# A change to a kernel

A Trainium2 kernel in raw Bass. Each change is traced through the code before it is run; then its result is given, and at the end why.

## The inputs

From the reference program:

~~~python
kernel_name = 'mk_seq_preln_d1_jaxref_r4_aff5db'
_drawn_inputs = setup_inputs
def setup_inputs(seed: int=0):
    np.random.seed(seed)
    _w = jnp.asarray
    def _L0_attn_setup():
        import jax, jax.numpy as jnp
        import numpy as np
        WINDOW = 16
        B, S, E, H = (2, 512, 256, 16)
        HD = E // H
        def _blocked_mask(seq_len: int) -> jnp.ndarray:
            i = jnp.arange(seq_len)[:, None]
            j = jnp.arange(seq_len)[None, :]
            return (j <= i) & (j >= i - WINDOW)
        key = jax.random.key(seed)
        k1, k2, k3, k4, k5, k6 = jax.random.split(key, 6)
        input_embeddings = jax.random.normal(k1, (B, S, E), dtype=jnp.float32)
        token_ids = jax.random.randint(k2, (B, S), 0, 8000, dtype=jnp.int64)
        in_proj_weight = jax.random.normal(k3, (3 * E, E), dtype=jnp.float32) * 0.02
        in_proj_bias = jax.random.normal(k4, (3 * E,), dtype=jnp.float32) * 0.02
        out_proj_weight = jax.random.normal(k5, (E, E), dtype=jnp.float32) * 0.02
        out_proj_bias = jax.random.normal(k6, (E,), dtype=jnp.float32) * 0.02
        return {'input_embeddings': input_embeddings, 'token_ids': token_ids, 'in_proj_weight': in_proj_weight, 'in_proj_bias': in_proj_bias, 'out_proj_weight': out_proj_weight, 'out_proj_bias': out_proj_bias}
    _L0_attn_in = _L0_attn_setup()
    def _L0_ffn_setup():
        import jax, jax.numpy as jnp
        import numpy as np
        D_MODEL = 256
        key = jax.random.key(seed)
        k_x, k_w, k_a1, k_a2 = jax.random.split(key, 4)
        x = jax.random.normal(k_x, (4, 512, D_MODEL), dtype=jnp.float32)
        weight = jax.random.normal(k_w, (D_MODEL, D_MODEL), dtype=jnp.float32) * 0.02
        aux_weight1 = jax.random.normal(k_a1, (D_MODEL, D_MODEL), dtype=jnp.float32) * 0.02
        aux_weight2 = jax.random.normal(k_a2, (D_MODEL, D_MODEL), dtype=jnp.float32) * 0.02
        bias = jnp.zeros((D_MODEL,), dtype=jnp.float32)
        return {'x': x, 'weight': weight, 'aux_weight1': aux_weight1, 'aux_weight2': aux_weight2, 'bias': bias}
    _L0_ffn_in = _L0_ffn_setup()
    _d = {'L0_attn_input_embeddings': _L0_attn_in['input_embeddings'], 'L0_attn_token_ids': _L0_attn_in['token_ids'], 'L0_attn_in_proj_weight': _L0_attn_in['in_proj_weight'], 'L0_attn_in_proj_bias': _L0_attn_in['in_proj_bias'], 'L0_attn_out_proj_weight': _L0_attn_in['out_proj_weight'], 'L0_attn_out_proj_bias': _L0_attn_in['out_proj_bias'], 'L0_ffn_weight': _L0_ffn_in['weight'], 'L0_ffn_aux_weight1': _L0_ffn_in['aux_weight1'], 'L0_ffn_aux_weight2': _L0_ffn_in['aux_weight2'], 'L0_ffn_bias': _L0_ffn_in['bias']}
    _x0 = _d['L0_attn_input_embeddings']
    _d['L0_attn_input_embeddings'] = jax.random.normal(jax.random.fold_in(jax.random.key(seed), 1), (4, 2048, 256), dtype=_x0.dtype)
    del _x0
    return _d
def setup_inputs(seed=0):
    import zlib
    import numpy as np
    out = dict(_drawn_inputs(seed))
    spreads = {'L0_ffn_bias': (0.0, 2.0)}
    factors = {'L0_attn_in_proj_weight': 8.0,
     'L0_attn_in_proj_bias': 8.0,
     'L0_attn_out_proj_weight': 8.0,
     'L0_attn_out_proj_bias': 12.593,
     'L0_ffn_weight': 8.0,
     'L0_ffn_aux_weight1': 8.0,
     'L0_ffn_aux_weight2': 8.0}
    for name, (base, spread) in spreads.items():
        noise = np.random.default_rng([zlib.crc32(name.encode()), seed]).standard_normal(out[name].shape)
        drawn = base * np.exp(spread * noise) if base else spread * noise
        out[name] = jnp.asarray(drawn.astype(out[name].dtype))
    for name, factor in factors.items():
        out[name] = (out[name] * factor).astype(out[name].dtype)
    return out
~~~

## The kernel

This version passes the check below. Parts that the changes do not touch are left out, as marked.

~~~python
from contextlib import ExitStack
import concourse.bass as bass
from concourse import mybir
F32 = mybir.dt.float32
BF16 = mybir.dt.bfloat16
F16 = mybir.dt.float16
I32 = mybir.dt.int32
ALU = mybir.AluOpType
ACT = mybir.ActivationFunctionType
AX = mybir.AxisListType
P = 128
BATCH, SEQ, EMB, HEADS = 4, 2048, 256, 16
HD = EMB // HEADS
WINDOW = 16
EPS = 1e-5
CHUNK = 512
CPB = SEQ // CHUNK
NCH = BATCH * CPB
TPC = CHUNK // P
HALVES = EMB // P
KBS = SEQ // P
HG = 4
# ... lines 23 to 27 left out
CONTRACT = DOT + PARTS
FAST_Q = (0, 0, 1)
FAST_K = (0, 1, 0)
FAST_DOT = len(FAST_Q) * HD
FAST_ROWS = FAST_DOT + 1
HALF_P = P // 2
PASS_HEADS = HEADS // HALVES
QUADS = PASS_HEADS // 2
KEYS = HALF_P
KBLOCKS = SEQ // KEYS
KPC = CHUNK // KEYS
V_COLS = HD + 1
V_ROW = HALVES * HG * V_COLS
# ... lines 41 to 44 left out
GUARD_K = 4096.0
# ... lines 46 to 55 left out
def carry(eng, passed):
    eng.sem_inc(passed, 1)
# ... lines 58 to 64 stand in the diff
    k_exact = nc.dram_tensor("k_exact", (PAIRS, PARTS, P, SEQ), BF16, kind="Internal").ap()
    row_guards = nc.dram_tensor("row_guards", (PAIRS, PARTS, HEADS // HALVES, SEQ), BF16, kind="Internal").ap()
    v_ones = nc.dram_tensor("v_ones", (PAIRS, 2, P, KBS, HG * 2 * HD), F32, kind="Internal").ap()
    context = nc.dram_tensor("context", (PAIRS, P, SEQ), F32, kind="Internal").ap()
    with ExitStack() as ctx:
        def sb(name, shape, dt=F32):
            return ctx.enter_context(nc.sbuf_tensor(name, shape, dt))
        def sem(name):
            return ctx.enter_context(nc.semaphore(name))
        keep = {
            "ident": sb("ident", [P, P]),
            "w_qkv": sb("w_qkv", [P, HALVES, 3 * EMB]),
            "w_o": sb("w_o", [P, HALVES, EMB]),
            "w_ffn": sb("w_ffn", [P, HALVES, EMB]),
            "bias_qk": sb("bias_qk", [P, 2 * HALVES]),
            "bias_v": sb("bias_v", [P, P]),
            "bias_o": sb("bias_o", [P, EMB]),
            "bias_f": sb("bias_f", [P, EMB]),
            "minus_half": sb("minus_half", [P, TPC]),
            "half_power": sb("half_power", [HEADS, 1]),
            "eps": sb("eps", [P, TPC]),
            "head_of": sb("head_of", [P, HALVES, HEADS], BF16),
# ... lines 87 to 92 left out
        with ExitStack() as fast:
            def fast_sb(name, shape, dt=F32):
                return fast.enter_context(nc.sbuf_tensor(name, shape, dt))
            lay = {
# ... lines 97 to 107 stand in the diff
def load_queries(sp, lay, step, hg, q_parts):
    b, qc = divmod(step, CPB)
    for e in range(2):
        for r in range(len(FAST_Q)):
            rows = slice(e * HALF_P + r * HD, e * HALF_P + (r + 1) * HD)
# ... lines 113 to 133 stand in the diff
        def bank(name, shape):
            return ctx.enter_context(nc.psum_tensor(name, shape, F32))
        def sem(name):
# ... lines 137 to 146 stand in the diff
        var_eps = sb("var_eps", [P, TPC])
        rstd = sb("rstd", [P, TPC])
# ... lines 149 to 151 left out
        squares = sb("squares", [P, 4, CHUNK], BF16)
        parts = sb("parts", [P, 2, 4, 2, CHUNK], F16)
        qk_sq = sb("qk_sq", [HEADS, 2, CPB])
        qk_max = sb("qk_max", [HEADS, 2])
# ... lines 156 to 175 stand in the diff
        eps_added = sem("eps_added")
        rstd_done = sem("rstd_done")
        xn_done = sem("xn_done")
        turned = sem("turned")
        turn_copied = sem("turn_copied")
        qk_ready = sem("qk_ready")
        qk_copied = sem("qk_copied")
        squared = sem("squared")
# ... lines 184 to 187 left out
        v_copied = sem("v_copied")
        norms_ready = sem("norms_ready")
        norms_copied = sem("norms_copied")
        max_done = sem("max_done")
        product_done = sem("product_done")
        worst_done = sem("worst_done")
# ... lines 194 to 272 stand in the diff
                pool.affine_select(out=half, in_=half, compare_op=ALU.is_ge, fill=1.0, base=0,
                                   pattern=[[1, FAST_BAND]], channel_multiplier=-1).then_inc(consts, 1)
                pool.wait_ge(consts, 9 + 2 * side)
                pool.affine_select(out=half, in_=half, compare_op=ALU.is_ge, fill=1.0, base=WINDOW,
                                   pattern=[[-1, FAST_BAND]], channel_multiplier=1).then_inc(consts, 1)
                pool.wait_ge(consts, 10 + 2 * side)
            pool.wait_ge(max_done, 2)
            pool.tensor_tensor(product[:], qk_max[:, 0:1], qk_max[:, 1:2], ALU.mult).then_inc(product_done, 1)
# ... lines 281 to 287 stand in the diff
                               ALU.add).then_inc(shift_done, 1)
        @block.vector
        def _(dve):
            def normalise_a(c):
                dve.wait_ge(x_in[c], 16)
                if c:
                    dve.wait_ge(rstd_done, c)
# ... lines 295 to 315 left out
            def step(c):
                par = c % 2
                dve.wait_ge(parts_out[par], c // 2 * 64)
                more = c < CPB - 1
                if more:
                    normalise_a(c + 1)
                split(c, 0)
                if more:
# ... lines 324 to 330 stand in the diff
                        vs[:, at:at + 4 * V_ROW].rearrange("p (k n d) -> p k n d", k=4, d=V_COLS)[:, :, :, 0:HD],
# ... lines 332 to 357 stand in the diff
        def _(act):
# ... lines 359 to 383 left out
        def _(pe):
            def turn(c, half):
                for t in range(TPC):
# ... lines 387 to 407 stand in the diff
                pe.wait_ge(turn_copied, c * 2 + 2)
                for j in range(4):
                    if c:
                        pe.wait_ge(squared, c * 4 + j - 3)
                    for k in range(HALVES):
                        last = pe.matmul(ps_qk[:, j], w_qkv[:, k, j * P:(j + 1) * P], xt[:, par, k],
                                         start=(k == 0), stop=(k == HALVES - 1))
                    last.then_inc(qk_ready, 1)
                if more:
                    pe.wait_ge(xn_done, c + 2)
                    turn(c + 1, 0)
                if c:
                    pe.wait_ge(norms_copied, c * 2)
# ... lines 421 to 426 stand in the diff
                        for side in range(2):
                            last = pe.matmul(ps_v[side * HALF_P:(side + 1) * HALF_P, kb],
                                             xt[:, par, k, kb * KEYS:(kb + 1) * KEYS],
                                             w_qkv[:, k, 2 * EMB + side * P:2 * EMB + (side + 1) * P],
# ... lines 431 to 444 stand in the diff
    return [(KPC * qc + 2 * KPC + i) % KBLOCKS for i in range(KBLOCKS)]
def masked_columns(qc, kb):
# ... lines 447 to 453 stand in the diff
        def bank(name, shape):
            return ctx.enter_context(nc.psum_tensor(name, shape, F32))
        def sem(name):
            return ctx.enter_context(nc.semaphore(name))
        ident, w_qkv, bias_qk, head_of = keep["ident"], keep["w_qkv"], keep["bias_qk"], keep["head_of"]
        qs, ks = lay["qs"], lay["ks"]
# ... lines 460 to 462 left out
        inverse = sb("inverse", [P, HALVES, CHUNK])
# ... lines 464 to 470 left out
        squares = sb("s_squares", [P, 4, CHUNK], BF16)
        parts = sb("s_parts", [P, 4, 2, CHUNK], F16)
        x2 = sb("s_x2", [P, TPC, EMB])
        f_xn = sb("s_f_xn", [P, TPC, EMB])
        f_xt = sb("s_f_xt", [P, HALVES, CHUNK])
        pre = sb("s_pre", [P, TPC, EMB])
        stats = sb("s_stats", [P, TPC, 6])
        mean_var = sb("s_mean_var", [P, TPC, 2])
        var_eps = sb("s_var_eps", [P, TPC])
        rstd = sb("s_rstd", [P, TPC])
# ... lines 481 to 484 left out
        qk_sq = sb("s_qk_sq", [HEADS, 2, CPB])
        qk_max = sb("s_qk_max", [HEADS, 2])
# ... lines 487 to 493 stand in the diff
        over = sb("s_over", [HEADS, 3, BATCH])
        over_any = sb("s_over_any", [HEADS, 1])
        scores = bank("scores", [P, HG, CHUNK])
        outs = bank("outs", [P, 2, CHUNK])
        spare = [bank("spare0", [P, CHUNK]), bank("spare1", [P, CHUNK])]
# ... lines 499 to 510 left out
        inverse_in = sem("inverse_in")
# ... lines 512 to 514 left out
        stats_done = sem("s_stats_done")
        eps_added = sem("s_eps_added")
        rstd_done = sem("s_rstd_done")
        xn_done = sem("s_xn_done")
        turned = sem("s_turned")
        turn_copied = sem("s_turn_copied")
        qk_ready = sem("s_qk_ready")
        qk_copied = sem("s_qk_copied")
        high_done = sem("s_high_done")
        low_done = sem("s_low_done")
        squared = sem("s_squared")
        v_ready = sem("s_v_ready")
        v_copied = sem("s_v_copied")
        norms_ready = sem("s_norms_ready")
        norms_copied = sem("s_norms_copied")
        max_done = sem("s_max_done")
        product_done = sem("s_product_done")
        worst_done = sem("s_worst_done")
# ... lines 533 to 539 stand in the diff
        y_ready = sem("s_y_ready")
# ... lines 541 to 552 left out
        stored = sem("s_stored")
# ... lines 554 to 559 stand in the diff
        def unit(u):
            step, r = divmod(u, STEP)
            b, qc = divmod(step, CPB)
            hg, i = divmod(r, KBLOCKS)
            return b, qc, hg, i, key_order(qc)[i]
# ... lines 565 to 586 left out
        def _(sp):
            def move_context(step, hg):
# ... lines 589 to 593 left out
                for side in range(2):
                    for c in range(HG):
                        rows = slice((side * HG + c) * HD, (side * HG + c + 1) * HD)
                        sp.dma_start(ctx_in[rows, hg], raw[32 * c:32 * c + HD, side]).then_inc(ctx_moved, 16)
                    heads = slice(hg * PASS_HEADS + side * HG, hg * PASS_HEADS + (side + 1) * HG)
                    sp.dma_start(row_sums[heads], raw[HD:P:32, side]).then_inc(sums_out, 16)
            def invert_sums(step):
                sp.wait_ge(sums_out, (step + 1) * 64)
# ... lines 602 to 617 stand in the diff
                dst = (q_parts, k_parts)[j // 2]
                sp.dma_start(dst[b * HALVES + j % 2, :, :, qc * CHUNK:(qc + 1) * CHUNK].rearrange("a p t -> p a t"),
                             parts[:, j]).then_inc(parts_out, 16)
# ... lines 621 to 624 left out
            def store_result(c):
                sp.wait_ge(result_done, c + 1)
                sp.dma_start(out_tiles[c], pre[:]).then_inc(stored, 16)
            def run_step(step):
                projects = step < PROJECTED
                b, qc = divmod(step, CPB)
                if step:
# ... lines 632 to 639 stand in the diff
                if projects:
# ... lines 641 to 645 left out
                if step + 1 < NCH and not qc == CPB - 1:
                    sp.wait_ge(scored, 2 * STEP * step + STEP)
                    load_queries(sp, lay, step + 1, 0, q_parts)
# ... lines 649 to 651 left out
                move_context(step, 0)
# ... lines 653 to 667 stand in the diff
            move_context(NCH - 1, 1)
# ... lines 669 to 672 left out
        def _(pool):
            bias = keep["bias_o"][:].unsqueeze(1).to_broadcast([P, TPC, EMB])
            def rsqrt(step):
                pool.wait_ge(stats_done, step + 1)
                pool.tensor_tensor(var_eps[:], mean_var[:, :, 1], keep["eps"][:], ALU.add).then_inc(eps_added, 1)
                pool.wait_ge(eps_added, step + 1)
                pool.tensor_tensor(rstd[:], var_eps[:], keep["minus_half"][:], ALU.pow).then_inc(rstd_done, 1)
# ... lines 680 to 689 left out
                pool.tensor_tensor(f_var_eps[:], f_mean_var[:, :, 1], keep["eps"][:], ALU.add).then_inc(f_eps_added, 1)
                pool.wait_ge(f_eps_added, c + 1)
                pool.tensor_tensor(f_rstd[:], f_var_eps[:], keep["minus_half"][:], ALU.pow).then_inc(f_rstd_done, 1)
# ... lines 693 to 725 left out
        def _(dve):
# ... lines 727 to 741 left out
            def invert(c):
# ... lines 743 to 749 left out
                    dve.wait_ge(inverse_out, c * 16)
# ... lines 751 to 757 stand in the diff
                for t in range(TPC):
                    dve.bn_stats(stats[:, t], xin[:, t]).then_inc(stats_step, 1)
            def mean_variance(step):
                dve.wait_ge(stats_step, step * TPC + TPC)
                if step:
                    dve.wait_ge(rstd_done, step)
# ... lines 764 to 806 left out
            def take_norms(step):
                b, qc = divmod(step, CPB)
                dve.wait_ge(norms_ready, step + 1)
                if b and qc == 0:
                    dve.wait_ge(max_done, 2 * b)
                for w in range(2):
                    dve.tensor_reduce(qk_sq[:, w, qc:qc + 1], spare[0][32 * w:32 * w + HEADS], AX.X,
                                      ALU.max).then_inc(norms_copied, 1)
            def take_maxima(b):
                dve.wait_ge(norms_copied, 2 * CPB * (b + 1))
                if b:
                    dve.wait_ge(worst_done, 2 * b)
                for w in range(2):
# ... lines 820 to 827 stand in the diff
                dve.wait_ge(y_ready, c * TPC + 2 * pair + 2)
                dve.tensor_tensor(x2[:, 2 * pair:2 * pair + 2], x2[:, 2 * pair:2 * pair + 2],
                                  spare[pair][:].rearrange("p (t e) -> p t e", t=2), ALU.add).then_inc(x2_done, 1)
# ... lines 831 to 864 left out
            def run_step(step):
# ... lines 866 to 868 left out
                for r in range(STEP):
# ... lines 870 to 890 left out
                    if projects and r == 19:
# ... lines 892 to 897 stand in the diff
                        f_statistics(f, 0)
# ... lines 899 to 984 left out
        def _(pe):
# ... lines 986 to 1001 left out
            def weigh(u):
# ... lines 1003 to 1011 left out
                vs = lay["vs"][b % 2]
                for c in range(HG):
                    at = kb * V_ROW + (hg * HG + c) * V_COLS
                    for side in range(2):
                        keys = slice(side * HALF_P, (side + 1) * HALF_P)
# ... lines 1017 to 1026 stand in the diff
                    last = pe.transpose(spare[half][:, t * P:(t + 1) * P], xin[:, t, half * P:(half + 1) * P], ident[:])
                last.then_inc(turned, 1)
            def project_qk(step, j, k):
                if k == 0:
                    if j < 2:
                        pe.wait_ge(turn_copied, step * 2 + 2)
# ... lines 1033 to 1038 stand in the diff
                if k == HALVES - 1:
                    last.then_inc(qk_ready, 1)
            def project_v(step, two):
                if two == 0:
                    pe.wait_ge(qk_copied, step * 4 + 4)
# ... lines 1044 to 1058 left out
            def sum_squares(step):
                pe.wait_ge(squared, step * 4 + 4)
                pe.wait_ge(qk_copied, step * 4 + 3)
                for j in range(4):
                    at = 32 * (j // 2)
                    last = pe.matmul(spare[0][at:at + HEADS], head_of[:, j % 2], squares[:, j],
                                     start=(j % 2 == 0), stop=(j % 2 == 1))
                last.then_inc(norms_ready, 1)
# ... lines 1067 to 1096 left out
            def run_step(step):
# ... lines 1098 to 1100 left out
                for r in range(STEP):
# ... lines 1102 to 1110 left out
                        turn(step, r - 8)
                    if projects and r in (12, 14):
# ... lines 1113 to 1118 stand in the diff
                        project_qk(step, 2, (r - 28) // 2)
                    if projects and r in (32, 33):
# ... lines 1121 to 1123 left out
                    if projects and r == 39:
                        sum_squares(step)
# ... lines 1126 to 1150 left out
        def sb(name, shape, dt=F32):
            return ctx.enter_context(nc.sbuf_tensor(name, shape, dt))
        def bank(name, shape):
            return ctx.enter_context(nc.psum_tensor(name, shape, F32))
        def sem(name):
            return ctx.enter_context(nc.semaphore(name))
        ident, w_qkv, bias_qk = keep["ident"], keep["w_qkv"], keep["bias_qk"]
# ... lines 1158 to 1160 left out
        mean_var = sb("e_mean_var", [P, TPC, 2])
        var_eps = sb("e_var_eps", [P, TPC])
        rstd = sb("e_rstd", [P, TPC])
# ... lines 1164 to 1171 left out
        ps_v = bank("e_ps_v", [P, TPC, EMB])
# ... lines 1173 to 1177 left out
        stats_done = sem("e_stats_done")
        eps_added = sem("e_eps_added")
        rstd_done = sem("e_rstd_done")
        xn_done = sem("e_xn_done")
        turned = sem("e_turned")
        turn_copied = sem("e_turn_copied")
        qk_ready = sem("e_qk_ready")
        qk_copied = sem("e_qk_copied")
        v_ready = sem("e_v_ready")
        v_copied = sem("e_v_copied")
# ... lines 1188 to 1219 left out
                pool.tensor_tensor(var_eps[:], mean_var[:, :, 1], keep["eps"][:], ALU.add).then_inc(eps_added, 1)
                pool.wait_ge(eps_added, c + 1)
                pool.tensor_tensor(rstd[:], var_eps[:], keep["minus_half"][:], ALU.pow).then_inc(rstd_done, 1)
# ... lines 1223 to 1307 left out
        def sb(name, shape, dt=F32):
            return ctx.enter_context(nc.sbuf_tensor(name, shape, dt))
        def sem(name):
            return ctx.enter_context(nc.semaphore(name))
        qs = sb("g_qs", [CONTRACT, HG, SEQ], BF16)
        ks = sb("g_ks", [CONTRACT, HG, SEQ], BF16)
        vs = sb("g_vs", [P, KBS, HG, 2 * HD])
# ... lines 1315 to 1329 left out
        consts = sem("g_consts")
# ... lines 1331 to 1337 left out
        guard_out = sem("g_guard_out")
# ... lines 1339 to 1448 left out
            dve.tensor_copy(ident_bf[:], keep["ident"][:]).then_inc(consts, 1)
# ... lines 1450 to 1504 left out
        def sb(name, shape, dt=F32):
            return ctx.enter_context(nc.sbuf_tensor(name, shape, dt))
        def bank(name, shape):
            return ctx.enter_context(nc.psum_tensor(name, shape, F32))
        def sem(name):
            return ctx.enter_context(nc.semaphore(name))
        ident = keep["ident"]
# ... lines 1512 to 1515 left out
        mean_var = sb("f_mean_var", [P, TPC, 2])
        var_eps = sb("f_var_eps", [P, TPC])
        rstd = sb("f_rstd", [P, TPC])
        xn = sb("f_xn", [P, TPC, EMB])
        xt = sb("f_xt", [P, HALVES, CHUNK])
        pre = sb("pre", [P, TPC, EMB])
# ... lines 1522 to 1532 left out
        stats_done = sem("f_stats_done")
        eps_added = sem("f_eps_added")
        rstd_done = sem("f_rstd_done")
        xn_done = sem("f_xn_done")
        turned = sem("f_turned")
        turn_copied = sem("f_turn_copied")
# ... lines 1539 to 1585 left out
            def rsqrt(c, b, cc):
                pool.wait_ge(stats_done, c + 1)
                pool.tensor_tensor(var_eps[:], mean_var[:, :, 1], keep["eps"][:], ALU.add).then_inc(eps_added, 1)
                pool.wait_ge(eps_added, c + 1)
                pool.tensor_tensor(rstd[:], var_eps[:], keep["minus_half"][:], ALU.pow).then_inc(rstd_done, 1)
# ... lines 1591 to 1632 left out
                    dve.tensor_tensor(pre[:, t], ps_f[:, t], keep["bias_f"][:], ALU.add).then_inc(pre_done, 1)
# ... lines 1634 to 1729 left out
~~~

## The check

Each version is built for the chip and then run in the instruction-level simulator with its race detector on. The run must end, and the outputs must be finite and agree with the reference within bounds. A version can fail by a data race, a semaphore race, a deadlock, NaN or inf, wrong values, a read of memory that it has not written, or a refusal by the build. The simulator fills memory that was never written with NaN and refuses most reads of bytes that still belong to an earlier tile.

## Change 1, to the kernel above

~~~diff
--- before.py
+++ after.py
@@ -58,7 +58,7 @@
 def bass_preln_layer(nc, x, w_qkv_t, b_qk, b_v, b_v_sides, w_o_t, b_o, w1_t, a1_t, a2, b_f, out):
     q_parts = nc.dram_tensor("q_parts", (PAIRS, 2, P, SEQ), F16, kind="Internal").ap()
     k_parts = nc.dram_tensor("k_parts", (PAIRS, 2, P, SEQ), F16, kind="Internal").ap()
-    guards = nc.dram_tensor("guards", (BATCH, HEADS, CHUNK), F16, kind="Internal").ap()
+    guard_keys = nc.dram_tensor("guard_keys", (1, HEADS // 2, SEQ), F16, kind="Internal").ap()
     row_sums = nc.dram_tensor("row_sums", (HEADS, CHUNK), F32, kind="Internal").ap()
     row_inverse = nc.dram_tensor("row_inverse", (HEADS, CHUNK), F32, kind="Internal").ap()
     q_exact = nc.dram_tensor("q_exact", (PAIRS, PARTS, P, SEQ), BF16, kind="Internal").ap()
@@ -97,11 +97,11 @@
                 "qs": fast_sb("qs", [P, HEADS // 2, CHUNK], F16),
                 "ks": fast_sb("ks", [P, HEADS // 2, SEQ], F16),
                 "vs": [fast_sb(f"vs{i}", [P, V_SIZE]) for i in range(2)],
+                "guard": fast_sb("guard", [HEADS, CHUNK], F16),
                 "qs_in": [sem(f"qs_in{hg}") for hg in range(HALVES)],
             }
-            first_batch(nc, keep, lay, x, w_qkv_t, b_qk, b_v_sides, w_o_t, b_o, w1_t, a1_t, a2, b_f,
-                        q_parts, k_parts, guards)
-            stream(nc, keep, lay, x, q_parts, k_parts, guards, row_sums, row_inverse, out)
+            first_batch(nc, keep, lay, x, w_qkv_t, b_qk, b_v_sides, w_o_t, b_o, b_f, q_parts, k_parts, guard_keys)
+            stream(nc, keep, lay, x, w1_t, a1_t, a2, q_parts, k_parts, row_sums, row_inverse, out)
         exact_project(nc, keep, x, b_v, q_exact, k_exact, v_ones)
         exact_attend(nc, keep, q_exact, k_exact, row_guards, v_ones, context)
         exact_finish(nc, keep, x, context, out)
@@ -113,21 +113,20 @@
             src = q_parts[b * HALVES + hg, FAST_Q[r], :, qc * CHUNK:(qc + 1) * CHUNK].rearrange(
                 "(u e d) t -> e d u t", e=2, d=HD)[e]
             sp.dma_start(lay["qs"][rows, hg * QUADS:(hg + 1) * QUADS], src).then_inc(lay["qs_in"][hg], 16)
-def load_keys(sp, lay, b, hg, k_parts):
+def load_keys(sp, lay, b, hg, k_parts, tokens):
     for e in range(2):
         for r in range(len(FAST_K)):
             rows = slice(e * HALF_P + r * HD, e * HALF_P + (r + 1) * HD)
-            src = k_parts[b * HALVES + hg, FAST_K[r]].rearrange("(u e d) t -> e d u t", e=2, d=HD)[e]
-            sp.dma_start(lay["ks"][rows, hg * QUADS:(hg + 1) * QUADS], src).then_inc(lay["qs_in"][hg], 16)
-def load_guards(sp, lay, b, hg, guards):
+            src = k_parts[b * HALVES + hg, FAST_K[r], :, tokens].rearrange("(u e d) t -> e d u t", e=2, d=HD)[e]
+            sp.dma_start(lay["ks"][rows, hg * QUADS:(hg + 1) * QUADS, tokens], src).then_inc(lay["qs_in"][hg], 16)
+def load_guards(sp, lay, hg, guard):
     for e in range(2):
         row = e * HALF_P + FAST_DOT
-        src = guards[b:b + 1, hg * PASS_HEADS:(hg + 1) * PASS_HEADS].rearrange("o (u e) t -> e o u t", e=2)[e]
-        sp.dma_start(lay["qs"][row:row + 1, hg * QUADS:(hg + 1) * QUADS], src).then_inc(lay["qs_in"][hg], 16)
+        sp.dma_start(lay["qs"][row:row + 1, hg * QUADS:(hg + 1) * QUADS],
+                     guard[hg * PASS_HEADS + e:(hg + 1) * PASS_HEADS:2]).then_inc(lay["qs_in"][hg], 16)
 def loads_until(step):
-    return 16 * (6 * (step + 1) + 8 * (step // CPB + 1))
-def first_batch(nc, keep, lay, x, w_qkv_t, b_qk, b_v_sides, w_o_t, b_o, w1_t, a1_t, a2, b_f,
-                q_parts, k_parts, guards):
+    return 16 * (6 * (step + 1) + 8 * (step // CPB + 1) + 6 * (CPB - 1))
+def first_batch(nc, keep, lay, x, w_qkv_t, b_qk, b_v_sides, w_o_t, b_o, b_f, q_parts, k_parts, guard_keys):
     with ExitStack() as ctx:
         def sb(name, shape, dt=F32):
             return ctx.enter_context(nc.sbuf_tensor(name, shape, dt))
@@ -137,10 +136,7 @@
             return ctx.enter_context(nc.semaphore(name))
         ident, w_qkv, bias_qk, head_of = keep["ident"], keep["w_qkv"], keep["bias_qk"], keep["head_of"]
         vs = lay["vs"][0]
-        w1t = sb("w1t", [P, HALVES, EMB])
-        a1t = sb("a1t", [P, HALVES, EMB])
-        a2s = sb("a2s", [P, HALVES, EMB])
-        a12 = sb("a12", [P, HALVES, EMB])
+        guard_row = sb("guard_row", [HEADS // 2, SEQ], F16)
         xin = sb("xin", [P, CPB, TPC, EMB])
         stats = sb("stats", [P, TPC, 6])
         mean_var = sb("mean_var", [P, TPC, 2])
@@ -156,20 +152,17 @@
         product = sb("product", [HEADS, 1])
         bound = sb("bound", [HEADS, 1])
         shift = sb("shift", [HEADS, 1])
-        guard = sb("guard", [HEADS, CHUNK], F16)
+        guard = lay["guard"]
         ps_turn = [bank("ps_turn1", [P, CHUNK]), bank("ps_turn0", [P, CHUNK])]
         ps_norm = ps_turn[1]
         ps_qk = bank("ps_qk", [P, 4, CHUNK])
         ps_v = bank("ps_v", [P, KPC, P])
-        ps_w = ps_v[:].rearrange("p k n -> p (k n)").rearrange("p (a n) -> p a n", n=EMB)
-        ffn_in = sem("ffn_in")
         bias_qk_in = sem("bias_qk_in")
         w_qkv_in = sem("w_qkv_in")
         rest_in = sem("rest_in")
         consts = sem("consts")
         cleared = sem("cleared")
-        a12_ready = sem("a12_ready")
-        a12_copied = sem("a12_copied")
+        guard_row_out = sem("guard_row_out")
         x_in = [sem(f"x_in{cc}") for cc in range(CPB)]
         stats_step = sem("stats_step")
         stats_done = sem("stats_done")
@@ -194,79 +187,86 @@
         bound_done = sem("bound_done")
         shift_done = sem("shift_done")
         guard_done = sem("guard_done")
-        guard_out = sem("guard_out")
         parts_out = [sem("parts_out0"), sem("parts_out1")]
         x_tiles = x.rearrange("(c t p) e -> c p t e", t=TPC, p=P)
         block = ctx.enter_context(nc.Block())
         @block.sync
         def _(sp):
             sp.dma_start(xin[:, 0], x_tiles[0]).then_inc(x_in[0], 16)
-            for dst, src in ((a1t, a1_t), (a2s, a2), (w1t, w1_t)):
-                sp.dma_start(dst[:], src.rearrange("(h p) n -> p h n", p=P)).then_inc(ffn_in, 16)
+            sp.dma_start(w_qkv[:], w_qkv_t.rearrange("(h p) n -> p h n", p=P)).then_inc(w_qkv_in, 16)
             sp.dma_start(bias_qk[:], b_qk).then_inc(bias_qk_in, 16)
-            sp.dma_start(w_qkv[:], w_qkv_t.rearrange("(h p) n -> p h n", p=P)).then_inc(w_qkv_in, 16)
             for cc in range(1, CPB):
                 sp.dma_start(xin[:, cc], x_tiles[cc]).then_inc(x_in[cc], 16)
             for side in range(2):
                 sp.dma_start(keep["bias_v"][side * HALF_P:(side + 1) * HALF_P],
                              b_v_sides[side].partition_broadcast(HALF_P)).then_inc(rest_in, 16)
-            sp.dma_start(keep["w_o"][:], w_o_t.rearrange("(h p) n -> p h n", p=P)).then_inc(rest_in, 16)
-            for dst, src in ((keep["bias_o"], b_o), (keep["bias_f"], b_f)):
-                sp.dma_start(dst[:], src.partition_broadcast(P)).then_inc(rest_in, 16)
+            sp.wait_ge(cleared, 1)
+            sp.dma_start(guard_keys[0], guard_row[:]).then_inc(guard_row_out, 16)
+            sp.wait_ge(guard_row_out, 16)
+            for e in range(2):
+                row = e * HALF_P + FAST_DOT
+                sp.dma_start(lay["ks"][row:row + 1], guard_keys).then_inc(rest_in, 16)
+            def load_chunk(cc):
+                sp.wait_ge(parts_out[cc % 2], (cc // 2 + 1) * 64)
+                for hg in range(HALVES):
+                    if cc == 0:
+                        load_queries(sp, lay, 0, hg, q_parts)
+                    load_keys(sp, lay, 0, hg, k_parts, slice(cc * CHUNK, (cc + 1) * CHUNK))
             for cc in range(CPB):
                 for j in range(4):
                     sp.wait_ge(low_done, cc * 4 + j + 1)
                     dst = (q_parts, k_parts)[j // 2]
                     sp.dma_start(dst[j % 2, :, :, cc * CHUNK:(cc + 1) * CHUNK].rearrange("a p t -> p a t"),
                                  parts[:, cc % 2, j]).then_inc(parts_out[cc % 2], 16)
-            for par in range(2):
-                sp.wait_ge(parts_out[par], CPB // 2 * 64)
+                if cc:
+                    load_chunk(cc - 1)
+            load_chunk(CPB - 1)
+            sp.wait_ge(guard_done, 1)
             for hg in range(HALVES):
-                load_queries(sp, lay, 0, hg, q_parts)
-                load_keys(sp, lay, 0, hg, k_parts)
-            sp.wait_ge(guard_done, 1)
-            sp.dma_start(guards[0], guard[:]).then_inc(guard_out, 16)
-            sp.wait_ge(guard_out, 16)
-            for hg in range(HALVES):
-                load_guards(sp, lay, 0, hg, guards)
-            sp.wait_ge(rest_in, 5 * 16)
+                load_guards(sp, lay, hg, guard)
+            sp.dma_start(keep["w_o"][:], w_o_t.rearrange("(h p) n -> p h n", p=P)).then_inc(rest_in, 16)
+            for dst, src in ((keep["bias_o"], b_o), (keep["bias_f"], b_f)):
+                sp.dma_start(dst[:], src.partition_broadcast(P)).then_inc(rest_in, 16)
+            sp.wait_ge(rest_in, 7 * 16)
         @block.gpsimd
         def _(pool):
-            pool.memset(ident[:], 0.0).then_inc(consts, 1)
-            pool.memset(head_of[:], 1.0).then_inc(consts, 1)
             pool.memset(keep["minus_half"][:], -0.5).then_inc(consts, 1)
             pool.memset(keep["eps"][:], EPS).then_inc(consts, 1)
-            pool.wait_ge(consts, 4)
+            pool.memset(ident[:], 0.0).then_inc(consts, 1)
+            pool.wait_ge(consts, 3)
             pool.affine_select(out=ident[:], in_=ident[:], compare_op=ALU.not_equal, fill=1.0, base=0,
                                pattern=[[-1, P]], channel_multiplier=1).then_inc(consts, 1)
+            def rsqrt(c):
+                pool.wait_ge(stats_done, c + 1)
+                pool.tensor_tensor(var_eps[:], mean_var[:, :, 1], keep["eps"][:], ALU.add).then_inc(eps_added, 1)
+                pool.wait_ge(eps_added, c + 1)
+                pool.tensor_tensor(rstd[:], var_eps[:], keep["minus_half"][:], ALU.pow).then_inc(rstd_done, 1)
+            def set_ones(buffer, count):
+                columns = lay["vs"][buffer][:, 0:KBLOCKS * V_ROW].rearrange("p (n d) -> p n d", d=V_COLS)
+                pool.memset(columns[:, :, HD:V_COLS], 1.0).then_inc(cleared, 1)
+                pool.memset(lay["vs"][buffer][:, KBLOCKS * V_ROW:], 1.0).then_inc(cleared, 1)
+                pool.wait_ge(cleared, count + 2)
+            rsqrt(0)
+            pool.wait_ge(consts, 4)
+            pool.wait_ge(rstd_done, 1)
+            pool.memset(guard_row[:], GUARD_K).then_inc(cleared, 1)
+            pool.wait_ge(cleared, 1)
+            pool.memset(head_of[:], 1.0).then_inc(consts, 1)
+            pool.wait_ge(consts, 5)
             pool.affine_select(out=head_of[:], in_=head_of[:], compare_op=ALU.is_ge, fill=0.0, base=0,
                                pattern=[[P, HALVES], [-HD, HEADS]], channel_multiplier=1).then_inc(consts, 1)
             pool.wait_ge(consts, 6)
             pool.affine_select(out=head_of[:], in_=head_of[:], compare_op=ALU.is_ge, fill=0.0, base=HD - 1,
                                pattern=[[-P, HALVES], [HD, HEADS]], channel_multiplier=-1).then_inc(consts, 1)
-            pool.wait_ge(consts, 7)
-            def rsqrt(c):
-                pool.wait_ge(stats_done, c + 1)
-                pool.tensor_tensor(var_eps[:], mean_var[:, :, 1], keep["eps"][:], ALU.add).then_inc(eps_added, 1)
-                pool.wait_ge(eps_added, c + 1)
-                pool.tensor_tensor(rstd[:], var_eps[:], keep["minus_half"][:], ALU.pow).then_inc(rstd_done, 1)
-            rsqrt(0)
-            pool.memset(lay["vs"][0][:], 1.0).then_inc(cleared, 1)
+            set_ones(0, 1)
+            rsqrt(1)
+            pool.wait_ge(rstd_done, 2)
             pool.memset(keep["half_power"][:], 0.5).then_inc(cleared, 1)
             pool.memset(keep["zeros"][:], 0.0).then_inc(cleared, 1)
-            rsqrt(1)
-            pool.wait_ge(rstd_done, 2)
-            pool.wait_ge(cleared, 3)
-            for hg in range(HALVES):
-                for e in range(2):
-                    pool.memset(lay["ks"][e * HALF_P + 32:(e + 1) * HALF_P, hg * QUADS:(hg + 1) * QUADS],
-                                GUARD_K).then_inc(cleared, 1)
-                    pool.wait_ge(cleared, 4 + 2 * hg + e)
             rsqrt(2)
             pool.memset(keep["allowed"][:], 0.0).then_inc(consts, 1)
             rsqrt(3)
-            pool.memset(lay["vs"][1][:], 1.0).then_inc(cleared, 1)
-            pool.wait_ge(cleared, 8)
+            set_ones(1, 5)
             pool.wait_ge(consts, 8)
             for side in range(2):
                 half = keep["allowed"][side * HALF_P:(side + 1) * HALF_P]
@@ -281,7 +281,7 @@
             pool.wait_ge(product_done, 1)
             pool.tensor_copy(keep["worst"][:, 0:2, 0], qk_max[:]).then_inc(worst_done, 1)
             pool.tensor_copy(keep["worst"][:, 2:3, 0], product[:]).then_inc(worst_done, 1)
-            pool.wait_ge(cleared, 8)
+            pool.wait_ge(cleared, 7)
             pool.tensor_tensor(bound[:], product[:], keep["half_power"][:], ALU.pow).then_inc(bound_done, 1)
             pool.wait_ge(bound_done, 1)
             pool.tensor_scalar(shift[:], bound[:], -MARGIN * GUARD_Q, HEADROOM * GUARD_Q, ALU.mult,
@@ -324,7 +324,12 @@
                     normalise_b(c + 1)
                 for j in range(1, 4):
                     split(c, j)
+                if c == 0:
+                    dve.wait_ge(cleared, 3)
+                    dve.wait_ge(rest_in, 2 * 16)
                 for k in range(KPC // 4):
+                    if k:
+                        take_norms(c)
                     dve.wait_ge(v_ready, c * 2 + k + 1)
                     at = (c * KPC + k * 4) * V_ROW
                     dve.tensor_tensor(
@@ -332,26 +337,21 @@
                         ps_v[:, k * 4:k * 4 + 4].rearrange("p k (n d) -> p k n d", d=HD),
                         keep["bias_v"][:].rearrange("p (n d) -> p n d", d=HD).unsqueeze(1).to_broadcast(
                             [P, 4, HALVES * HG, HD]), ALU.add).then_inc(v_copied, 1)
+            def take_norms(c):
                 dve.wait_ge(norms_ready, c + 1)
                 for w in range(2):
                     dve.tensor_reduce(qk_sq[:, w, c:c + 1], ps_norm[32 * w:32 * w + HEADS], AX.X,
                                       ALU.max).then_inc(norms_copied, 1)
+                if c == CPB - 1:
+                    dve.wait_ge(norms_copied, 2 * CPB)
+                    for w in range(2):
+                        dve.tensor_reduce(qk_max[:, w:w + 1], qk_sq[:, w], AX.X, ALU.max).then_inc(max_done, 1)
             normalise_a(0)
-            dve.wait_ge(consts, 4)
+            dve.wait_ge(consts, 2)
             normalise_b(0)
-            for half in range(HALVES):
-                dve.wait_ge(a12_ready, HALVES)
-                dve.tensor_copy(a12[:, half], ps_w[:, half]).then_inc(a12_copied, 1)
-            for half in range(HALVES):
-                dve.wait_ge(a12_ready, 2 * HALVES)
-                dve.tensor_copy(keep["w_ffn"][:, half], ps_w[:, 2 + half]).then_inc(a12_copied, 1)
-            dve.wait_ge(cleared, 3)
-            dve.wait_ge(rest_in, 5 * 16)
             for c in range(CPB):
                 step(c)
-            dve.wait_ge(norms_copied, 2 * CPB)
-            for w in range(2):
-                dve.tensor_reduce(qk_max[:, w:w + 1], qk_sq[:, w], AX.X, ALU.max).then_inc(max_done, 1)
+            dve.wait_ge(cleared, 7)
             dve.wait_ge(shift_done, 1)
             dve.tensor_scalar(guard[:], keep["zeros"][:], shift[:], None, ALU.add).then_inc(guard_done, 1)
         @block.scalar
@@ -387,21 +387,22 @@
                     last = pe.transpose(ps_turn[half][:, t * P:(t + 1) * P], xn[:, t, half * P:(half + 1) * P],
                                         ident[:])
                 last.then_inc(turned, 1)
-            pe.wait_ge(consts, 7)
+            pe.wait_ge(consts, 4)
             pe.wait_ge(xn_done, 1)
             turn(0, 0)
             turn(0, 1)
-            pe.wait_ge(ffn_in, 3 * 16)
-            for stage, (left, right) in enumerate(((a1t, a2s), (w1t, a12))):
-                if stage:
-                    pe.wait_ge(a12_copied, HALVES)
-                for half in range(HALVES):
-                    for k in range(HALVES):
-                        last = pe.matmul(ps_w[:, 2 * stage + half], left[:, k, half * P:(half + 1) * P], right[:, k],
-                                         start=(k == 0), stop=(k == HALVES - 1))
-                    last.then_inc(a12_ready, 1)
             pe.wait_ge(w_qkv_in, 16)
-            pe.wait_ge(a12_copied, 2 * HALVES)
+            def sum_squares(c):
+                pe.wait_ge(squared, c * 4 + 4)
+                if c < CPB - 1:
+                    pe.wait_ge(turn_copied, c * 2 + 4)
+                if c == 0:
+                    pe.wait_ge(consts, 7)
+                for j in range(4):
+                    at = 32 * (j // 2)
+                    last = pe.matmul(ps_norm[at:at + HEADS], head_of[:, j % 2], squares[:, j],
+                                     start=(j % 2 == 0), stop=(j % 2 == 1))
+                last.then_inc(norms_ready, 1)
             def step(c):
                 par = c % 2
                 more = c < CPB - 1
@@ -421,6 +422,8 @@
                 if more:
                     turn(c + 1, 1)
                 for kb in range(KPC):
+                    if kb == KPC // 2:
+                        sum_squares(c)
                     if c and kb % 4 == 0:
                         pe.wait_ge(v_copied, c * 2 - 1 + kb // 4)
                     for k in range(HALVES):
@@ -431,14 +434,6 @@
                                              start=(k == 0), stop=(k == HALVES - 1))
                     if kb % 4 == 3:
                         last.then_inc(v_ready, 1)
-                pe.wait_ge(squared, c * 4 + 4)
-                if more:
-                    pe.wait_ge(turn_copied, c * 2 + 4)
-                for j in range(4):
-                    at = 32 * (j // 2)
-                    last = pe.matmul(ps_norm[at:at + HEADS], head_of[:, j % 2], squares[:, j],
-                                     start=(j % 2 == 0), stop=(j % 2 == 1))
-                last.then_inc(norms_ready, 1)
             for c in range(CPB):
                 step(c)
 def key_order(qc):
@@ -447,7 +442,7 @@
     at = kb * KEYS - qc * CHUNK
     lo, hi = max(at, 0), min(at + FAST_BAND, CHUNK)
     return (lo, hi - lo, lo - at) if lo < hi else None
-def stream(nc, keep, lay, x, q_parts, k_parts, guards, row_sums, row_inverse, out):
+def stream(nc, keep, lay, x, w1_t, a1_t, a2, q_parts, k_parts, row_sums, row_inverse, out):
     with ExitStack() as ctx:
         def sb(name, shape, dt=F32):
             return ctx.enter_context(nc.sbuf_tensor(name, shape, dt))
@@ -487,7 +482,7 @@
         product = sb("s_product", [HEADS, 1])
         bound = sb("s_bound", [HEADS, 1])
         shift = sb("s_shift", [HEADS, 1])
-        guard = sb("s_guard", [HEADS, CHUNK], F16)
+        guard = lay["guard"]
         fine = sb("s_fine", [P, 1])
         bad = sb("s_bad", [P, 1])
         any_bad = sb("s_any_bad", [P, 1])
@@ -533,7 +528,11 @@
         bound_done = sem("s_bound_done")
         shift_done = sem("s_shift_done")
         guard_done = sem("s_guard_done")
-        guard_out = sem("s_guard_out")
+        ffn_in = sem("ffn_in")
+        a12_ready = sem("a12_ready")
+        a12_copied = sem("a12_copied")
+        ffn_ready = sem("ffn_ready")
+        ffn_copied = sem("ffn_copied")
         parts_out = sem("s_parts_out")
         x2_in = sem("x2_in")
         biased = sem("s_biased")
@@ -554,6 +553,7 @@
         fine_ready = sem("fine_ready")
         over_step = sem("over_step")
         all_bad = sem("all_bad")
+        a1t, a2s, w1t, a12 = f_xn[:, 0:2], f_xn[:, 2:4], pre[:, 0:2], pre[:, 2:4]
         x_tiles = x.rearrange("(c t p) e -> c p t e", t=TPC, p=P)
         out_tiles = out.rearrange("(c t p) e -> c p t e", t=TPC, p=P)
         PROJECTED = NCH - CPB
@@ -602,16 +602,15 @@
                 sp.dma_start(sums[:], row_sums.rearrange("h (k t) -> (h k) t", t=64)).then_inc(sums_in, 16)
                 sp.wait_ge(inverted, step + 1)
                 if step:
-                    sp.wait_ge(inverse_in, step * 256)
+                    sp.wait_ge(inverse_in, step * 32)
                 sp.dma_start(row_inverse.rearrange("h (k t) -> (h k) t", t=64), sums_inv[:]).then_inc(inverse_out, 16)
                 sp.wait_ge(inverse_out, (step + 1) * 16)
                 if step:
                     sp.wait_ge(ctx_scaled, step * HALVES)
                 for hg in range(HALVES):
-                    for h in range(PASS_HEADS):
-                        head = hg * PASS_HEADS + h
-                        sp.dma_start(inverse[h * HD:(h + 1) * HD, hg],
-                                     row_inverse[head].partition_broadcast(HD)).then_inc(inverse_in, 16)
+                    heads = row_inverse[hg * PASS_HEADS:(hg + 1) * PASS_HEADS]
+                    sp.dma_start(inverse[:, hg], heads.unsqueeze(1).to_broadcast([PASS_HEADS, HD, CHUNK])
+                                 ).then_inc(inverse_in, 16)
             def store_part(step, j):
                 b, qc = divmod(step + CPB, CPB)
                 sp.wait_ge(low_done, step * 4 + j + 1)
@@ -632,8 +631,8 @@
                     sp.wait_ge(scored, 2 * STEP * step)
                     load_queries(sp, lay, step, 1, q_parts)
                     if qc == 0:
-                        load_keys(sp, lay, b, 1, k_parts)
-                        load_guards(sp, lay, b, 1, guards)
+                        load_keys(sp, lay, b, 1, k_parts, slice(0, SEQ))
+                        load_guards(sp, lay, 1, guard)
                     start_chunk(step - 1)
                     move_context(step - 1, 1)
                     invert_sums(step - 1)
@@ -653,15 +652,15 @@
                 if projects and qc == CPB - 1:
                     sp.wait_ge(scored, 2 * STEP * step + STEP)
                     sp.wait_ge(parts_out, (step + 1) * 64)
-                    load_keys(sp, lay, b + 1, 0, k_parts)
+                    load_keys(sp, lay, b + 1, 0, k_parts, slice(0, SEQ))
                     load_queries(sp, lay, step + 1, 0, q_parts)
                     sp.wait_ge(guard_done, b + 1)
-                    sp.dma_start(guards[b + 1], guard[:]).then_inc(guard_out, 16)
-                    sp.wait_ge(guard_out, (b + 1) * 16)
-                    load_guards(sp, lay, b + 1, 0, guards)
+                    load_guards(sp, lay, 0, guard)
                 if step:
                     store_result(step - 1)
             sp.dma_start(xin[:], x_tiles[CPB]).then_inc(x_in, 16)
+            for dst, src in ((a1t, a1_t), (a2s, a2), (w1t, w1_t)):
+                sp.dma_start(dst, src.rearrange("(h p) n -> p h n", p=P)).then_inc(ffn_in, 16)
             for step in range(NCH):
                 run_step(step)
             start_chunk(NCH - 1)
@@ -751,7 +750,7 @@
                 dve.reciprocal(sums_inv[:], sums_floor[:]).then_inc(inverted, 1)
             def scale_context(c, half):
                 dve.wait_ge(ctx_moved, (c + 1) * 256)
-                dve.wait_ge(inverse_in, (c + 1) * 256)
+                dve.wait_ge(inverse_in, (c + 1) * 32)
                 dve.tensor_tensor(ctx_in[:, half], ctx_in[:, half], inverse[:, half], ALU.mult).then_inc(ctx_scaled, 1)
             def statistics(step):
                 dve.wait_ge(x_in, step * 16 + 16)
@@ -820,8 +819,8 @@
                     dve.tensor_reduce(qk_max[:, w:w + 1], qk_sq[:, w], AX.X, ALU.max).then_inc(max_done, 1)
             def write_guard(b):
                 dve.wait_ge(shift_done, b + 1)
-                if b:
-                    dve.wait_ge(guard_out, b * 16)
+                for hg in range(HALVES):
+                    dve.wait_ge(lay["qs_in"][hg], loads_until(b * CPB))
                 dve.tensor_scalar(guard[:], keep["zeros"][:], shift[:], None, ALU.add).then_inc(guard_done, 1)
             def add_attention(c, pair):
                 dve.wait_ge(biased, c + 1)
@@ -892,6 +891,13 @@
                         take_qk(step, 1)
                     if projects and r == 20:
                         split_low(step, 1)
+                    if step == 0 and r == 24:
+                        dve.wait_ge(a12_ready, 1)
+                        dve.tensor_copy(a12, spare[0][:].rearrange("p (h n) -> p h n", n=EMB)).then_inc(a12_copied, 1)
+                    if step == 0 and r == 53:
+                        dve.wait_ge(ffn_ready, 1)
+                        dve.tensor_copy(keep["w_ffn"][:], spare[1][:].rearrange("p (h n) -> p h n", n=EMB)
+                                        ).then_inc(ffn_copied, 1)
                     if finishes and r == 23:
                         add_attention(f, 0)
                     if finishes and r == 24:
@@ -1017,10 +1023,25 @@
                         last = pe.matmul(outs[32 * c:32 * c + 32, side], vs[keys, at:at + 2 * HD],
                                          probs[keys, u % RING, c], start=(i == 0), stop=(i == KBLOCKS - 1))
                 last.then_inc(summed, 1)
+            def fold_ffn(stage):
+                if stage == 0:
+                    pe.wait_ge(ffn_in, 3 * 16)
+                    pe.wait_ge(qk_copied, 1)
+                else:
+                    pe.wait_ge(a12_copied, 1)
+                    pe.wait_ge(v_copied, 1)
+                left, right, done = ((a1t, a2s, a12_ready), (w1t, a12, ffn_ready))[stage]
+                for half in range(HALVES):
+                    for k in range(HALVES):
+                        last = pe.matmul(spare[stage][:, half * EMB:(half + 1) * EMB],
+                                         left[:, k, half * P:(half + 1) * P], right[:, k],
+                                         start=(k == 0), stop=(k == HALVES - 1))
+                last.then_inc(done, 1)
             def turn(step, half):
                 pe.wait_ge(xn_done, step * 2 + 2)
                 if half == 0 and step:
                     pe.wait_ge(v_copied, step * 2)
+                    pe.wait_ge(ffn_copied, 1)
                     if step > 1:
                         pe.wait_ge(pre_done, step * 2 - 2)
                 for t in range(TPC):
@@ -1033,6 +1054,7 @@
                     elif step:
                         pe.wait_ge(x2_done, (step - 1) * 2 + j - 1)
                     else:
+                        pe.wait_ge(a12_copied, 1)
                         pe.wait_ge(qk_copied, step * 4 + j - 1)
                 last = pe.matmul(spare[j % 2][:], w_qkv[:, k, j * P:(j + 1) * P], xt[:, k],
                                  start=(k == 0), stop=(k == HALVES - 1))
@@ -1113,6 +1135,8 @@
                         project_qk(step, 0, (r - 12) // 2)
                     if projects and r in (16, 18):
                         project_qk(step, 1, (r - 16) // 2)
+                    if step == 0 and r in (22, 50):
+                        fold_ffn((r - 22) // 28)
                     if finishes and r in (20, 22, 24, 26):
                         project_out(f, (r - 20) // 2)
                     if projects and r in (28, 30):
~~~

### Trace

1. Hunks in order.
 - DRAM: `guards` replaced by `guard_keys` (1, 8, 2048) F16. `guard` becomes a shared SBUF tile in `lay`. Both function signatures change.
 - `load_keys` takes `tokens`; `load_guards` copies from SBUF `guard`; `loads_until` gains `6 * (CPB - 1)`.
 - `first_batch`: the FFN weights leave, and `guard_row` [8, 2048] F16, `guard_row_out` and a shared `guard` arrive.
 - SP: new DMA order; `rest_in` now counts seven DMAs; chunked key loads.
 - Pool: reordered constants, `set_ones` in place of whole `vs` memsets, no `ks` memset, new `consts` and `cleared` numbers.
 - DVE: waits on `cleared` 3 and `rest_in` move into `step`, the latter now for `2 * 16` where it was `5 * 16`; `take_norms` moves between the two V copies.
 - PE: `sum_squares` moves before kb 4; the fold moves to `stream`.
 - `stream`: `fold_ffn` in `spare`, with weights in `f_xn` and `pre`; `ffn_in`, `a12_*`, `ffn_*`; `inverse` loaded by two DMAs a step; `write_guard` waits on `qs_in`.

2. Load counts. Per `hg` at step 0, queries give 2·3 = 6 DMAs, keys give 6 for each of 4 chunks = 24, and guards give 2, so 32. `loads_until(0)` is 16·(6 + 8 + 18) = 16·32. For step 4, later batches add 6 keys and 2 guards, and queries total 30: 30 + 24 + 8 + 2 = 64. The formula gives 30 + 16 + 18 = 64. The counts agree.

3. Does `ks` lose bytes that are read? Before, rows 32 to 63 of each half were filled with `GUARD_K`. Now key loads write rows 0 to 47, and `lay["ks"][row:row + 1]` writes rows 48 and 112. `FAST_ROWS` is 49. The score matmul is left out, but the printed loads write only rows 0 to 48 of `qs` as well, so nothing printed needs row 49. The `guard_keys` write is ordered before its readback by `sp.wait_ge(guard_row_out, 16)`.

4. Does `set_ones` cover the weight reads? V_COLS = 17. The column at offset 16 of every group is set, the tail past `KBLOCKS * V_ROW` is set, and columns 0 to 15 are written by DVE over the four chunks. A 32-wide read from `at` reaches the next group or the tail. All of it is written before `stream` begins for buffer 0.

5. Pool counters. `cleared`: `guard_row` makes 1 and Pool waits for 1; `set_ones(0, 1)` makes 2 and 3 and waits for 3; `half_power` and `zeros` make 4 and 5; `set_ones(1, 5)` makes 6 and 7 and waits for 7. DVE's `cleared` 3 therefore means all three, because 4 cannot come before Pool's own wait. `cleared` 7 covers `zeros` before the guard write. `consts`: three memsets, a wait for 3, the ident select makes 4, a wait for 4, `head_of` makes 5, and its selects 6 and 7. PE's 4 and 7 match. DVE's `consts` 2 can stand while the third memset is in flight. The producers share one Pool queue, which is strict FIFO, and DVE's printed lines in `first_batch` do not read these tiles.

6. Now `rest_in`. SP issues two `bias_v` halves, each `.then_inc(rest_in, 16)`. It then does `sp.wait_ge(cleared, 1)`, the `guard_row` DMA, and `sp.wait_ge(guard_row_out, 16)`. Then it runs `sp.dma_start(lay["ks"][row:row + 1], guard_keys).then_inc(rest_in, 16)` twice. Before its first V copy DVE does `dve.wait_ge(rest_in, 2 * 16)` and reads `bias_v`. Is 32 necessarily the two bias halves?

7. Between the bias DMAs and the two `ks` DMAs SP waits only on `cleared` and `guard_row_out`. Neither is raised by a bias DMA. `cleared` 1 follows Pool's `guard_row`, which depends on the first x chunk; `guard_row_out` belongs to another DMA. The Trainium skill's DMA page says that completion is not FIFO per issuing engine, and that two in-flight DMAs sharing a semaphore can let a lower threshold pass before the earlier one has landed. So bias half 0 plus one `ks` row can give 32 with bias half 1 still outstanding. DVE then reads `bias_v` partitions 64 to 127 early.

8. Does another line hold DVE or the `ks` DMAs back? The next wait before the V copy is `dve.wait_ge(v_ready, c * 2 + k + 1)`, from PE matmuls that do not read `bias_v`. The `ks` DMAs wait for nothing DVE does after its `rest_in` wait: `guard_row` needs `rstd_done` 1, from the statistics of chunk 0, long before `step(0)`. So all four increments can precede or straddle the wait. The code before waited `5 * 16` for exactly five DMAs, a total that only all of them can reach. The finding: this wait can be met by different increments.

9. The final `sp.wait_ge(rest_in, 7 * 16)` counts 2 + 2 + 3 = 7, the whole total, and is sound.

10. Chunked loads: `load_chunk(cc)` waits `parts_out[cc % 2]` at (cc // 2 + 1)·64. For cc = 0 that is 64. Parity 0's second group needs `low_done` of chunk 2, and DVE's `step(2)` starts with `parts_out[0]` ≥ 64. So no later increment can stand in for an earlier one.

11. `sum_squares` for c = 0: PE waits `squared` 4, `turn_copied` 4 and `consts` 7 before writing `ps_norm`. `take_norms(c)` waits `norms_ready` c+1 before DVE reads it. PE signals the first `v_ready` before kb 4, so DVE's first copy does not wait behind the norms. No cycle shows, though ACT's lines are left out.

12. `fold_ffn`: stage 0 at r = 22 waits `ffn_in` 48, all three loads, and `qk_copied` 1, which frees `spare[0]`. DVE copies it out at r = 24; `project_qk(0, 2)` at r = 28 has `pe.wait_ge(a12_copied, 1)`. Stage 1 at r = 50 waits `a12_copied` and `v_copied` 1, and `turn` of step 1 waits `ffn_copied` 1. Which bank each V half uses is left out.

13. `inverse_in`: two DMAs a step, 32, matching `(c + 1) * 32`. `load_guards` has [1, 4, 512] against [4, 512], equal element counts; the Trainium skill does not say whether such a pair is refused. SBUF in `first_batch` loses four 2 KiB tiles per partition and gains a 4 KiB row.

14. `write_guard(b)` waits both `qs_in` semaphores at `loads_until(b * CPB)`, which covers the guard copies reading `guard`, so its overwrite is ordered.

15. Weighing: the shape question of step 13 is open without evidence of refusal. The `rest_in` wait is unsound on the printed lines, and a detector that tracks which increments can satisfy a wait should report it at the start of the first block. It is likely named as a semaphore race; its consequence, the early read of `bias_v`, would be the data-race form. The forecast is a semaphore race on `rest_in`.

Verdict before the run: it fails with a semaphore race (chance of passing: 10 in 100).

### Result

The version failed with a semaphore race.

~~~text
SemaphoreRace: DVE (I-297) waits for semaphore $105 rest_in >= 32, which can be met by SP (I-58) (incremented it to 16), SP (I-59) (incremented it to 32) and also by SP (I-63) (incremented it to 48), SP (I-64) (incremented it to 64): on hardware the wait may pass after either.
~~~

## Trying a fix

Steps 6 to 8 found this fault. DVE (I-297) waits for `rest_in` >= 32, meant for the `bias_v` halves, SP (I-58) and SP (I-59). SP (I-63) and SP (I-64), the two `ks` row loads, can meet it too. They need another semaphore.

~~~diff
--- before.py
+++ after.py
@@ -206,5 +206,5 @@
             for e in range(2):
                 row = e * HALF_P + FAST_DOT
-                sp.dma_start(lay["ks"][row:row + 1], guard_keys).then_inc(rest_in, 16)
+                sp.dma_start(lay["ks"][row:row + 1], guard_keys).then_inc(guard_row_out, 16)
             def load_chunk(cc):
                 sp.wait_ge(parts_out[cc % 2], (cc // 2 + 1) * 64)
@@ -228,5 +228,6 @@
             for dst, src in ((keep["bias_o"], b_o), (keep["bias_f"], b_f)):
                 sp.dma_start(dst[:], src.partition_broadcast(P)).then_inc(rest_in, 16)
-            sp.wait_ge(rest_in, 7 * 16)
+            sp.wait_ge(guard_row_out, 3 * 16)
+            sp.wait_ge(rest_in, 5 * 16)
         @block.gpsimd
         def _(pool):
~~~

`guard_row_out` reaches 16 before the two row loads are issued, then 48. `rest_in` counts two bias halves, and its three later loads follow `guard_done`, which DVE raises after its wait for 32. The final totals, 48 and 80, cover all six loads. No new tile or semaphore is needed. The remaining risk is a hidden fault in `stream`, likely in the bank use of `fold_ffn`, whose neighbouring lines are left out. Chance of passing: 77 in 100.

The patched version passed the check.

The run confirms that the totals and the split are accepted; the patched version was not run on a chip. The patch cures the fault: the three later `rest_in` increments follow DVE's wait through `guard_done`, and the row loads are issued after SP's wait for 16. It adds no order to DVE and gives up no part of the change. The forecast's "cover all six loads" is wrong: 48 and 80 cover seven loads and the `guard_row` store.

## Why change 1 failed

The rule is the message's: a wait for a count must not be met by increments other than the ones it stands for. The Trainium skill's DMA page states the hazard behind it, since DMAs complete in no fixed order per issuing engine. Before the change, all five DMAs on `rest_in` were awaited at `5 * 16`, the full total, which no subset could reach. On a chip the failing version's wait for `2 * 16` could let DVE add stale bytes of `bias_v`; that version was not run on a chip.

The trace in hindsight. Steps 6 to 8 decided it, and they hold. Step 9's total of seven is right for the failing version; the patched version splits it between `rest_in` and `guard_row_out`.

Step 5 is true in "PE's 4 and 7 match." but incomplete as a check of `consts`: the `allowed` memset makes 8, and Pool's `consts` 8 wait was not counted; it too is met only by all eight.

Step 3 rests on the left-out score matmul, steps 11 and 12 partly on left-out ACT and V-bank lines. The patched version keeps the `load_guards` shapes of step 13, so that doubt is settled for the build and simulator.

To carry over. When a wait on a shared DMA semaphore stands for only a part of its total, list every DMA that increments it. Check that each DMA the wait does not count is ordered either after the awaited ones have landed or after the wait itself has passed; one of the two is enough.
